# Start-up and second-projection scheduling: split attribute copy with an earlier start-table round trip, layernorm halves moved around the W0 reduction, ScalarE prologue reordered

A Trainium2 kernel in raw Bass, reviewed for correctness before it was run.

## The reference

~~~python
import numpy as np
import jax
import jax.numpy as jnp
def _softmax(x, axis=-1):
    return jax.nn.softmax(x, axis=axis)
def _gelu(x):
    return jax.nn.gelu(x, approximate=True)
def _silu(x):
    return jax.nn.silu(x)
def _sigmoid(x):
    return jax.nn.sigmoid(x)
def _layernorm(x, axis=-1, eps=1e-05):
    m = jnp.mean(x, axis=axis, keepdims=True)
    v = jnp.var(x, axis=axis, keepdims=True)
    return (x - m) / jnp.sqrt(v + eps)
def _scatter_add(tgt, idx, src, axis=0):
    return tgt.at[idx].add(src)
def _segment_sum(src, seg, n):
    return jax.ops.segment_sum(src, seg, n)
kernel_name = 'mk_gnn_preln_d4_gnn_r8_c9e156'
def setup_inputs(seed: int=0):
    np.random.seed(seed)
    _w = jnp.asarray
    def _rec_inputs():
        import jax
        import jax.numpy as jnp
        _gk = jax.random.key(seed)
        x = -0.000202 + 1 * jax.random.normal(jax.random.fold_in(_gk, 1), (6250, 64), jnp.float32)
        _s = jax.random.randint(jax.random.fold_in(_gk, 2), (100000,), 0, 6250, jnp.int32)
        _d = jax.random.randint(jax.random.fold_in(_gk, 3), (100000,), 0, 6250, jnp.int32)
        _loop = jnp.arange(6250, dtype=jnp.int32)
        src = jnp.concatenate([_s, _d, _loop])
        dst = jnp.concatenate([_d, _s, _loop])
        _o = jnp.argsort(dst, stable=True)
        src = src[_o]
        dst = dst[_o]
        edge_attr_8 = 0.000254156 + 0.999948 * jax.random.normal(jax.random.fold_in(_gk, 12), (206250, 8), jnp.float32)
        edge_type_16 = jax.random.randint(jax.random.fold_in(_gk, 14), (206250,), 0, 16, jnp.int32)
        edge_weight = jax.random.uniform(jax.random.fold_in(_gk, 15), (206250,), jnp.float32, 0.0, 1)
        return (x, src, dst, edge_attr_8, edge_type_16, edge_weight)
    x, src, dst, edge_attr_8, edge_type_16, edge_weight = _rec_inputs()
    def _L0_gnn_setup():
        import jax, jax.numpy as jnp
        import numpy as np
        N_NODES = 12500
        N_EDGES = 156250
        IN_DIM = 64
        OUT_DIM = 64
        N_BASES = 16
        L2_EPS = 1e-12
        key = jax.random.key(seed)
        ks = jax.random.split(key, 7)
        return {'x': jax.random.normal(ks[0], (N_NODES, IN_DIM), dtype=jnp.float32), 'edge_index': jax.random.randint(ks[1], (2, N_EDGES), 0, N_NODES, dtype=jnp.int64) if jax.config.jax_enable_x64 else jax.random.randint(ks[1], (2, N_EDGES), 0, N_NODES, dtype=jnp.int32), 'basis_msg_wt': jax.random.normal(ks[2], (IN_DIM, OUT_DIM, N_BASES), dtype=jnp.float32) * 0.1, 'basis_msg_bias': jax.random.normal(ks[3], (OUT_DIM, N_BASES), dtype=jnp.float32) * 0.1, 'basis_self_wt': jax.random.normal(ks[4], (IN_DIM, OUT_DIM, N_BASES), dtype=jnp.float32) * 0.1, 'basis_self_bias': jax.random.normal(ks[5], (OUT_DIM, N_BASES), dtype=jnp.float32) * 0.1, 'lin_comb': jax.random.normal(ks[6], (1, N_BASES), dtype=jnp.float32) * 0.1}
    _L0_gnn_all = _L0_gnn_setup()
    _L0_gnn_in = {k: v for k, v in _L0_gnn_all.items() if k in ('basis_msg_wt', 'basis_msg_bias', 'basis_self_wt', 'basis_self_bias', 'lin_comb')}
    del _L0_gnn_all
    def _L1_gnn_setup():
        import jax, jax.numpy as jnp
        import numpy as np
        N_NODES = 12500
        N_EDGES = 125000
        D_IN = 64
        D_OUT = 64
        N_RELS = 16
        key = jax.random.key(seed)
        k1, k2, k3, k4, k5 = jax.random.split(key, 5)
        feat = jax.random.normal(k1, (N_NODES, D_IN), dtype=jnp.float32)
        weight = jax.random.normal(k2, (N_RELS, D_IN, D_OUT), dtype=jnp.float32) * 0.05
        src = jax.random.randint(k3, (N_EDGES,), 0, N_NODES)
        dst = jax.random.randint(k4, (N_EDGES,), 0, N_NODES)
        etypes = jax.random.randint(k5, (N_EDGES,), 0, N_RELS)
        return {'feat': feat, 'weight': weight, 'src': src, 'dst': dst, 'etypes': etypes}
    _L1_gnn_all = _L1_gnn_setup()
    _L1_gnn_in = {k: v for k, v in _L1_gnn_all.items() if k in ('weight',)}
    del _L1_gnn_all
    def _L2_gnn_setup():
        import jax, jax.numpy as jnp
        import numpy as np
        N_NODES = 12500
        N_EDGES = 150000
        N_DIM = 64
        def _spmm(edge_vals, edge_index, x):
            dst, src = (edge_index[0], edge_index[1])
            msgs = edge_vals[:, None] * x[src]
            return jax.ops.segment_sum(msgs, dst, num_segments=x.shape[0])
        key = jax.random.key(seed)
        k1, k2, k3 = jax.random.split(key, 3)
        all_emb = jax.random.normal(k1, (N_NODES, N_DIM), dtype=jnp.float32) * 0.1
        edge_vals = jax.random.uniform(k2, (N_EDGES,), dtype=jnp.float32)
        edge_index = jax.random.randint(k3, (2, N_EDGES), 0, N_NODES, dtype=jnp.int64)
        return {'all_emb': all_emb, 'edge_vals': edge_vals, 'edge_index': edge_index, 'n_layers': 3}
    _L2_gnn_all = _L2_gnn_setup()
    _L2_gnn_in = {k: v for k, v in _L2_gnn_all.items() if k in ()}
    del _L2_gnn_all
    def _L3_gnn_setup():
        import jax, jax.numpy as jnp
        import numpy as np
        N = 12500
        E = 200000
        IN = 64
        OUT = 64
        ED = 8
        H1 = OUT
        H2 = OUT // 2
        NEG_SLOPE = 0.01
        key = jax.random.key(seed)
        ks = jax.random.split(key, 16)
        s = 0.05
        x = jax.random.normal(ks[0], (N, IN), dtype=jnp.float32)
        edge_index = jax.random.randint(ks[1], (2, E), 0, N, dtype=jnp.int64)
        edge_attr = jax.random.normal(ks[2], (E, ED), dtype=jnp.float32)
        W_src = jax.random.normal(ks[3], (OUT, IN), dtype=jnp.float32) * s
        b_src = jnp.zeros((OUT,), jnp.float32)
        W_tgt = jax.random.normal(ks[4], (OUT, IN), dtype=jnp.float32) * s
        b_tgt = jnp.zeros((OUT,), jnp.float32)
        W_edge = jax.random.normal(ks[5], (OUT, ED), dtype=jnp.float32) * s
        b_edge = jnp.zeros((OUT,), jnp.float32)
        W1 = jax.random.normal(ks[6], (H1, 3 * OUT), dtype=jnp.float32) * s
        b1 = jnp.zeros((H1,), jnp.float32)
        W2 = jax.random.normal(ks[7], (H2, H1), dtype=jnp.float32) * s
        b2 = jnp.zeros((H2,), jnp.float32)
        W3 = jax.random.normal(ks[8], (1, H2), dtype=jnp.float32) * s
        b3 = jnp.zeros((1,), jnp.float32)
        return dict(x=x, edge_index=edge_index, edge_attr=edge_attr, W_src=W_src, b_src=b_src, W_tgt=W_tgt, b_tgt=b_tgt, W_edge=W_edge, b_edge=b_edge, W1=W1, b1=b1, W2=W2, b2=b2, W3=W3, b3=b3)
    _L3_gnn_all = _L3_gnn_setup()
    _L3_gnn_in = {k: v for k, v in _L3_gnn_all.items() if k in ('W_src', 'b_src', 'W_tgt', 'b_tgt', 'W_edge', 'b_edge', 'W1', 'b1', 'W2', 'b2', 'W3', 'b3')}
    del _L3_gnn_all
    return {'x': x, 'src': src, 'dst': dst, 'edge_attr_8': edge_attr_8, 'edge_type_16': edge_type_16, 'edge_weight': edge_weight, 'L0_gnn_basis_msg_wt': _L0_gnn_in['basis_msg_wt'], 'L0_gnn_basis_msg_bias': _L0_gnn_in['basis_msg_bias'], 'L0_gnn_basis_self_wt': _L0_gnn_in['basis_self_wt'], 'L0_gnn_basis_self_bias': _L0_gnn_in['basis_self_bias'], 'L0_gnn_lin_comb': _L0_gnn_in['lin_comb'], 'L1_gnn_weight': _L1_gnn_in['weight'], 'L3_gnn_W_src': _L3_gnn_in['W_src'], 'L3_gnn_b_src': _L3_gnn_in['b_src'], 'L3_gnn_W_tgt': _L3_gnn_in['W_tgt'], 'L3_gnn_b_tgt': _L3_gnn_in['b_tgt'], 'L3_gnn_W_edge': _L3_gnn_in['W_edge'], 'L3_gnn_b_edge': _L3_gnn_in['b_edge'], 'L3_gnn_W1': _L3_gnn_in['W1'], 'L3_gnn_b1': _L3_gnn_in['b1'], 'L3_gnn_W2': _L3_gnn_in['W2'], 'L3_gnn_b2': _L3_gnn_in['b2'], 'L3_gnn_W3': _L3_gnn_in['W3'], 'L3_gnn_b3': _L3_gnn_in['b3']}
def reference(x, src, dst, edge_attr_8, edge_type_16, edge_weight, L0_gnn_basis_msg_wt, L0_gnn_basis_msg_bias, L0_gnn_basis_self_wt, L0_gnn_basis_self_bias, L0_gnn_lin_comb, L1_gnn_weight, L3_gnn_W_src, L3_gnn_b_src, L3_gnn_W_tgt, L3_gnn_b_tgt, L3_gnn_W_edge, L3_gnn_b_edge, L3_gnn_W1, L3_gnn_b1, L3_gnn_W2, L3_gnn_b2, L3_gnn_W3, L3_gnn_b3):
    import jax
    import jax.numpy as jnp
    def _L0_gnn_ref(x, edge_index, basis_msg_wt, basis_msg_bias, basis_self_wt, basis_self_bias, lin_comb):
        import jax, jax.numpy as jnp
        import numpy as np
        N_NODES = 12500
        N_EDGES = 156250
        IN_DIM = 64
        OUT_DIM = 64
        N_BASES = 16
        L2_EPS = 1e-12
        c = lin_comb[0]
        W_msg = jnp.einsum('iob,b->io', basis_msg_wt, c)
        b_msg = basis_msg_bias @ c
        W_self = jnp.einsum('iob,b->io', basis_self_wt, c)
        b_self = basis_self_bias @ c
        src, dst = (edge_index[0], edge_index[1])
        msg = x[src] @ W_msg + b_msg
        agg = jax.ops.segment_sum(msg, dst, num_segments=x.shape[0])
        x_self = x @ W_self + b_self
        out = agg + x_self
        norm = jnp.linalg.norm(out, axis=-1, keepdims=True)
        return out / jnp.maximum(norm, L2_EPS)
    def _L1_gnn_ref(feat, weight, src, dst, etypes):
        import jax, jax.numpy as jnp
        import numpy as np
        N_NODES = 12500
        N_EDGES = 125000
        D_IN = 64
        D_OUT = 64
        N_RELS = 16
        h = feat[src]
        n_rels = weight.shape[0]
        e, d_out = (h.shape[0], weight.shape[2])
        def step(m, rw):
            r, w_r = rw
            mask = jnp.where(etypes == r, 1.0, 0.0).astype(h.dtype)
            m = m + mask[:, None] * (h @ w_r)
            return (m, None)
        m0 = jnp.zeros((e, d_out), dtype=h.dtype)
        m, _ = jax.lax.scan(step, m0, (jnp.arange(n_rels), weight))
        out = jax.ops.segment_sum(m, dst, num_segments=feat.shape[0])
        return out
    def _L2_gnn_ref(all_emb, edge_vals, edge_index, n_layers):
        import jax, jax.numpy as jnp
        import numpy as np
        N_NODES = 12500
        N_EDGES = 150000
        N_DIM = 64
        def _spmm(edge_vals, edge_index, x):
            dst, src = (edge_index[0], edge_index[1])
            msgs = edge_vals[:, None] * x[src]
            return jax.ops.segment_sum(msgs, dst, num_segments=x.shape[0])
        emb = all_emb
        acc = all_emb
        for _ in range(n_layers):
            emb = _spmm(edge_vals, edge_index, emb)
            acc = acc + emb
        return acc / jnp.float32(n_layers + 1)
    def _L3_gnn_ref(x, edge_index, edge_attr, W_src, b_src, W_tgt, b_tgt, W_edge, b_edge, W1, b1, W2, b2, W3, b3):
        import jax, jax.numpy as jnp
        import numpy as np
        N = 12500
        E = 200000
        IN = 64
        OUT = 64
        ED = 8
        H1 = OUT
        H2 = OUT // 2
        NEG_SLOPE = 0.01
        src, tgt = (edge_index[0], edge_index[1])
        x_source = x @ W_src.T + b_src
        x_target = x @ W_tgt.T + b_tgt
        edge_trans = edge_attr @ W_edge.T + b_edge
        combined = jnp.concatenate([x_source[src], x_target[tgt], edge_trans], axis=1)
        h = jax.nn.leaky_relu(combined @ W1.T + b1, NEG_SLOPE)
        h = jax.nn.leaky_relu(h @ W2.T + b2, NEG_SLOPE)
        e = (h @ W3.T + b3)[:, 0]
        e = jax.nn.relu(e)
        msg = e[:, None] * x_source[src]
        out = jax.ops.segment_sum(msg, tgt, num_segments=x.shape[0])
        return out + x_target
    edge_index = jnp.stack([src, dst])
    h = jnp.maximum(_layernorm(x, axis=-1), 0.0)
    x = x + _L0_gnn_ref(h, edge_index, L0_gnn_basis_msg_wt, L0_gnn_basis_msg_bias, L0_gnn_basis_self_wt, L0_gnn_basis_self_bias, L0_gnn_lin_comb)
    h = jnp.maximum(_layernorm(x, axis=-1), 0.0)
    x = x + _L1_gnn_ref(h, L1_gnn_weight, src, dst, edge_type_16)
    h = jnp.maximum(_layernorm(x, axis=-1), 0.0)
    x = x + _L2_gnn_ref(h, edge_weight, edge_index, 3)
    h = jnp.maximum(_layernorm(x, axis=-1), 0.0)
    x = x + _L3_gnn_ref(h, edge_index, edge_attr_8, L3_gnn_W_src, L3_gnn_b_src, L3_gnn_W_tgt, L3_gnn_b_tgt, L3_gnn_W_edge, L3_gnn_b_edge, L3_gnn_W1, L3_gnn_b1, L3_gnn_W2, L3_gnn_b2, L3_gnn_W3, L3_gnn_b3)
    return x
_drawn_inputs = setup_inputs
def setup_inputs(seed=0):
    import zlib
    import numpy as np
    out = dict(_drawn_inputs(seed))
    spreads = {'L3_gnn_b_src': (0.0, 0.8),
     'L3_gnn_b_tgt': (0.0, 0.8),
     'L3_gnn_b_edge': (0.0, 0.8),
     'L3_gnn_b1': (0.0, 2.0),
     'L3_gnn_b2': (0.0, 2.0)}
    factors = {'edge_attr_8': 8.0,
     'L0_gnn_basis_self_wt': 8.0,
     'L0_gnn_basis_self_bias': 45.719,
     'L3_gnn_W_src': 8.0,
     'L3_gnn_W_tgt': 8.0,
     'L3_gnn_W_edge': 8.0,
     'L3_gnn_W1': 8.0,
     'L3_gnn_W2': 8.0,
     'L3_gnn_W3': 8.0}
    for name, (base, spread) in spreads.items():
        noise = np.random.default_rng([zlib.crc32(name.encode()), seed]).standard_normal(out[name].shape)
        drawn = base * np.exp(spread * noise) if base else spread * noise
        out[name] = jnp.asarray(drawn.astype(out[name].dtype))
    for name, factor in factors.items():
        out[name] = (out[name] * factor).astype(out[name].dtype)
    return out
~~~

## The kernel before

This version passed the check below.

Parts that the change does not touch are left out, as marked.

~~~python
from contextlib import ExitStack
import concourse.bass as bass
from concourse import mybir
F32 = mybir.dt.float32
I32 = mybir.dt.int32
I16 = mybir.dt.int16
ALU = mybir.AluOpType
ACT = mybir.ActivationFunctionType
AX = mybir.AxisListType
P = 128
LN_EPS = 1e-5
L2_EPS = 1e-12
NEG_SLOPE = 0.01
G = 8
R = 4
def gnn_kernel(nc, x, src, dst, edge_attr, etype, eweight, msg_wt, msg_b, self_wt, self_b, lin, rel_w,
               W_src, b_src, W_tgt, b_tgt, W_edge, b_edge, W1, b1, W2, b2, W3, b3, out):
    N, D = x.shape
    E = src.shape[0]
    EA = edge_attr.shape[1]
    NREL = rel_w.shape[0]
    NBASE = msg_wt.shape[2]
    H2 = W2.shape[0]
    NODE_BLOCKS = -(-N // P)
    BG = 4
    NJ = -(-NODE_BLOCKS // BG)
    NB = NJ * BG
    NP = NB * P
    TILES = -(-E // P)
    assert NJ % 2 == 1 and NJ >= 5
    NC = -(-(TILES + NODE_BLOCKS - 1) // P)
    STEPS = NC * P
    assert STEPS % (G * R) == 0 and D == 64 and G * EA == 64 and H2 == 32
    NG = STEPS // G
    PAD_DST = NODE_BLOCKS * P - 1
    assert PAD_DST >= N
    DA = D + 1
    NH = 3
    assert NC % 2 == 1 and NC >= 5
    assert NB * P + P < 2 ** 15
    LN_SPLIT = 3 * BG
    RW = (4 + EA) * P + 1
    NT = G
    ACC_ROWS = NP + P
    EDGE = 2
    with ExitStack() as ctx:
        def sb(name, shape, dt=F32):
            return ctx.enter_context(nc.sbuf_tensor(name, shape, dt))
        def sem(name):
            return ctx.enter_context(nc.semaphore(name))
        def dram(name, shape, dt=F32):
            return nc.dram_tensor(name, shape, dt).ap()
# ... lines 53 to 62 left out
        X = sb("X", [P, NB * D])
        H = sb("H", [P, NB * DA])
        pair = sb("pair", [P, 2, NB * D])
        TMP = pair[:, 0, :]
        AG = pair[:, 1, :]
# ... lines 68 to 82 left out
        S = sb("S", [P, 2, G, P])
        ST = sb("ST", [P, 2, G, P])
# ... lines 85 to 95 left out
        TO = sb("TO", [P, BG * NREL * D])
        HS = sb("HS", [P, 2, BG * DA])
        HT = sb("HT", [DA, 2, BG * P])
# ... lines 99 to 108 left out
        WR = sb("WR", [D, NREL * D])
# ... lines 110 to 119 left out
        W4 = sb("W4", [DA, 4 * D])
        We = sb("We", [EA, D])
        Web = sb("Web", [G * EA, G, D])
        b1c = sb("b1c", [P, 1])
        b1s = sb("b1s", [P, 1])
        b2c = sb("b2c", [2 * H2, 1])
        b3c = sb("b3c", [P, 1])
        dstI = TO[:, BG * D:BG * D + STEPS].bitcast(I32)
        srcI = TO[:, BG * D + STEPS:BG * D + 2 * STEPS].bitcast(I32)
        wI = wT[:].bitcast(I32)
        tyI = relT[:].bitcast(I32)
        rec_buf = (gat[:, 0:2, :].rearrange("p r f -> p (r f)"), S[:].rearrange("p h k n -> p (h k n)"))
        startB = rec_buf[0][:, 0:STEPS]
        blo = sb("blo", [P, NC])
        cnt = sb("cnt", [P, NC])
        edgeB = sb("edgeB", [P, 2, NC], I32)
        start = sb("start", [P, NC])
        q = sb("q", [P, NC])
        tot = sb("tot", [P, 1])
        tile_i = sb("tile_i", [P, NC], I32)
        tcol = sb("tcol", [P, 2], I32)
        nblk = sb("nblk", [P, 1])
        blkf = sb("blkf", [P, 1])
        blki = sb("blki", [P, 1], I32)
        fld = gat[:, 2, 0:4 * P]
        fld16 = gat[:, 2, 4 * P:5 * P].bitcast(I16).rearrange("p (t e) -> p t e", t=2)
        eo = gat[:, 3, :]
        ps = [ctx.enter_context(nc.psum_tensor(f"ps{i}", [P, 512], F32)) for i in range(8)]
        SEMS = """src_rows gathers_begun turns_begun zero_ok pool_const const_ok edges_in lin_in w_in w0_ok rel_in mlp_in mlp_const mlp_T mlp_Tc
            mlp_mm mlp_c web_in rec_out attr_out start_out start_in base_mm tcol_ok stair_f
            stair_T stair_e stair_out tiles_ok blk_in stair_done dve stair_d x_in ln_var ln_std ln_ok hs_ok
            hT_ps ht_ok proj_ps proj_mv nrm_in nrm_out tabs_zero hop_done hop_ST hop_M msg_ps msg_ok sum_ps rows_ok dup_ok sum_mv idx_ok mm_ok S_ok acc_ok
            esc_ok ST_ok aT_ps aT_ok pre_ps pre_ok h1_ps h1_sb h1_ok h2_ps h2_sb h2_ok e_ps ge_ok pass_ok out_in
# ... lines 153 to 163 left out
        def sum_buf(t):
            return AG if t == 0 else (TMP, gat[:].rearrange("p r f -> p (r f)")[:, 0:NB * D])[t % 2]
        def sum_sem(t):
            return 0 if t == 0 else 1 + t % 2
# ... lines 168 to 171 left out
        FULL = E // STEPS
        REST = E - FULL * STEPS
        NFULL = N // P
        PZ = next(u for u in range(1, 64) if ACC_ROWS % (P * u) == 0 and ACC_ROWS // (P * u) <= G)
        NREST = N - NFULL * P
        TF = E // P
        EREST = (E - TF * P) * EA
        assert 0 < EREST and STEPS - TF - 1 <= P and P * EA <= 2 * G * D
        def wait(eng, semaphore, value):
            if not isinstance(value, int) or value > 0:
# ... lines 182 to 187 left out
        def column_turns(eng, body):
            body(0, 0)
            with eng.Fori(0, (NC - 3) // 2) as i:
                for h in range(2):
                    body(i * 2 + (h + 1), 1 - h)
            body(NC - 2, 1)
            body(NC - 1, 0)
        @block.sync
        def _(sp):
            sp.wait_ge(s_["zero_ok"], 1)
            for dstb, a in ((dstI, dst), (srcI, src), (wI, eweight.bitcast(I32)), (tyI, etype)):
                sp.dma_start(dstb[0:FULL, :], a[0:FULL * STEPS].rearrange("(p j) -> p j", j=STEPS)).then_inc(s_["edges_in"], 16)
                sp.dma_start(dstb[FULL:FULL + 1, 0:REST], a[FULL * STEPS:E].rearrange("(p j) -> p j", p=1)).then_inc(s_["edges_in"], 16)
            sp.dma_start(Xv[:, 0:NFULL, :], x[0:NFULL * P, :].rearrange("(b p) f -> p b f", p=P)).then_inc(s_["x_in"], 16)
            sp.dma_start(Xv[0:NREST, NFULL, :], x[NFULL * P:N, :]).then_inc(s_["x_in"], 16)
            for half, (wt, bias) in enumerate(((msg_wt, msg_b), (self_wt, self_b))):
                wv = srcT if half == 0 else rowT
                sp.dma_start(wv[0:D, 0:D * NBASE].bitcast(F32), wt.rearrange("i o b -> i (o b)")).then_inc(s_["w_in"], 16)
                sp.dma_start(wv[D:DA, 0:D * NBASE].bitcast(F32), bias.rearrange("(u o) b -> u (o b)", u=1)).then_inc(s_["w_in"], 16)
            sp.dma_start(linB[:], lin.to_broadcast([DA, NBASE])).then_inc(s_["w_in"], 16)
            sp.dma_start(WR[:].rearrange("i (r o) -> i r o", r=NREL), rel_w.rearrange("r i o -> i r o")).then_inc(s_["rel_in"], 16)
            col = lambda a: a.rearrange("(p u) -> p u", u=1)
            sp.wait_ge(s_["zero_ok"], 2)
            for o, i in ((As[:, 0:D], W_src), (As[:, D:DA], col(b_src)), (At[:, 0:D], W_tgt), (At[:, D:DA], col(b_tgt)),
                         (Ae[:], W_edge), (be[:], col(b_edge)), (W1n[:], W1),
                         (W2n[0:H2, 0:D], W2), (W2n[H2:2 * H2, D:P], W2),
                         (W3n[0:1, 0:H2], W3), (W3n[1:2, H2:2 * H2], W3),
                         (b1s[0:D, :], col(b1)), (b1s[D:P, :], col(b1)), (b2c[0:H2, :], col(b2)), (b2c[H2:2 * H2, :], col(b2)),
                         (b3c[:], b3.rearrange("(u v) -> u v", u=1).to_broadcast([P, 1]))):
                sp.dma_start(o, i).then_inc(s_["mlp_in"], 16)
            attrs = rec_d[:, 4 * P:(4 + EA) * P]
            flat = edge_attr.bitcast(I32).rearrange("e a -> (e a)")
            sp.dma_start(attrs[0:TF, :], flat[0:TF * P * EA].rearrange("(t j) -> t j", j=P * EA)).then_inc(s_["rec_out"], 16)
            sp.dma_start(attrs[TF:TF + 1, 0:EREST], flat[TF * P * EA:E * EA].rearrange("(u j) -> u j", u=1)).then_inc(s_["rec_out"], 16)
            zeros = pre[:].rearrange("p h f -> p (h f)").bitcast(I32)
            sp.dma_start(attrs[TF:TF + 1, EREST:P * EA], zeros[0:1, 0:P * EA - EREST]).then_inc(s_["rec_out"], 16)
            sp.dma_start(attrs[TF + 1:STEPS, :], zeros[0:STEPS - TF - 1, 0:P * EA]).then_inc(s_["rec_out"], 16)
            sp.wait_ge(s_["src_rows"], 1)
            for f, b in enumerate((srcI, dstI, wI, tyI)):
                sp.dma_start(rec_d.rearrange("(p c) j -> p c j", c=NC)[:, :, f * P:(f + 1) * P],
                             b.rearrange("p (c j) -> p c j", j=P)).then_inc(s_["rec_out"], 16)
            sp.wait_ge(s_["tiles_ok"], 1)
            sp.dma_start(start_d.rearrange("(p c) -> p c", c=NC), start[:]).then_inc(s_["start_out"], 16)
            sp.dma_start(rec_d.rearrange("(p c) j -> p c j", c=NC)[:, :, RW - 1:RW], q[:].bitcast(I32).rearrange("p (c u) -> p c u", u=1),
                         allow_slow_non_contiguous=True).then_inc(s_["rec_out"], 16)
            sp.wait_ge(s_["start_out"], 16)
            sp.dma_start(startB, start_d.rearrange("(u s) -> u s", u=1).to_broadcast([P, STEPS])).then_inc(s_["start_in"], 16)
            def tables(n, tab, width):
                hb = BG // 2
                def group(j):
                    for h in range(2):
                        sp.wait_ge(s_["proj_mv"], (n * NJ + j) * BG + (h + 1) * hb)
                        if not isinstance(j, int):
                            sp.sem_inc(s_["turns_begun"], 1)
                        sp.dma_start(tab.rearrange("(p b) f -> p b f", p=P)[:, bass.ds(j * BG + h * hb, hb), :],
                                     TO[:, h * hb * width:(h + 1) * hb * width].rearrange("p (b f) -> p b f", f=width)).then_inc(tab_out[h], 16)
                turns(sp, NJ, group)
            tables(0, tab0, D)
            with sp.Fori(0, NC) as c:
                sp.wait_ge(s_["stair_f"], c + 1)
                sp.dma_start(rel_d[bass.ds(c * P, P), :], fld16[:, 1, :]).then_inc(s_["stair_out"], 16)
                sp.dma_start(src_d[bass.ds(c * P, P), :], fld16[:, 0, :]).then_inc(s_["stair_out"], 16)
                sp.dma_start(blk_d[bass.ds(c * P, P)].rearrange("(p u) -> p u", u=1), blki[:]).then_inc(s_["stair_out"], 16)
                sp.wait_ge(s_["stair_e"], c + 1)
                sp.dma_start(attr_s[bass.ds(c * (P // G), P // G), :, :].rearrange("g p m -> p g m"),
                             eo.rearrange("p (g m) -> p g m", m=G * EA)).then_inc(s_["attr_out"], 16)
            sp.wait_ge(s_["stair_out"], 48 * NC)
            sp.wait_ge(s_["attr_out"], 16 * NC)
            sp.dma_start(blkR[:], blk_d.rearrange("(u s) -> u s", u=1)).then_inc(s_["blk_in"], 16)
            for k in range(G):
                if k == 0:
                    sp.wait_ge(s_["mlp_c"], 3)
                sp.dma_start(Web[k * EA:(k + 1) * EA, k, :], We[:]).then_inc(s_["web_in"], 16)
            sp.wait_ge(s_["zero_ok"], 2)
            for m in range(NH):
                for t in range(NT):
                    sp.wait_ge(s_["mm_ok"], R + 1 + (m * NT + t) * ((NG - 2 * R) // (NH * NT)))
                    sp.dma_start(acc_d[m][t].rearrange("(p u b) f -> p u (b f)", p=P, u=PZ),
                                 pre[:, 0, 0:ACC_ROWS * D // (P * PZ)].rearrange("p (v w) -> p v w", v=1).to_broadcast([P, PZ, ACC_ROWS * D // (P * PZ)])).then_inc(s_["tabs_zero"], 16)
            tables(1, tab1, NREL * D)
            for h in range(2):
                sp.wait_ge(tab_out[h], 32 * NJ)
            for m in range(NH):
                def rows(i):
                    for r in range(R):
                        g = i * R + r
                        wait(sp, s_["hop_M"], m * NG + g - R + 1)
                        for t, tab in enumerate((rel_d, src_d)):
                            sp.dma_start(raw[:, r, t, :], tab[bass.ds(g * G, G), :].rearrange("(u k) e -> u (k e)", u=1)
                                         .to_broadcast([P, G * P])).then_inc(rows_in[r], 16)
                turns(sp, NG // R, rows)
                for h in range(2):
                    sp.wait_ge(scat_ok[h], (m + 1) * NG * 16 * (G // 2))
                sp.wait_ge(s_["hop_done"], m + 1)
                for t in range(NT):
                    for half in range(2):
                        if t >= 3:
                            sp.wait_ge(s_["sum_mv"], m * 2 * (NT - 1) + 2 * (t - 3) + half + 1)
                        blk0, blk1 = half * NB // 2, (half + 1) * NB // 2
                        sp.dma_start(sum_buf(t)[:, blk0 * D:blk1 * D].rearrange("p (b f) -> p b f", f=D),
                                     acc_d[m][t][0:NP, :].rearrange("(p b) f -> p b f", p=P)[:, blk0:blk1, :]).then_inc(sum_in[sum_sem(t)][half], 16)
            tables(2, tab3, 2 * D)
            sp.wait_ge(s_["proj_mv"], 3 * NJ * BG)
            def edge_rows(i):
                for r in range(R):
                    g = i * R + r
                    wait(sp, s_["ST_ok"], g - R + 1)
                    sp.dma_start(raw[:, r, 0, :], rel_d[bass.ds(g * G, G), :].rearrange("(u k) e -> u (k e)", u=1)
                                 .to_broadcast([P, G * P])).then_inc(rows_in[r], 16)
                    wait(sp, s_["aT_ps"], g - R + 1)
                    sp.dma_start(attrG[:, r, :], attr_s[bass.ds(g, 1), :, :].rearrange("g p m -> (g p) m")).then_inc(attr_in[r], 16)
            for h in range(2):
                sp.wait_ge(tab_out[h], 48 * NJ)
            turns(sp, NG // R, edge_rows)
            sp.wait_ge(s_["pass_ok"], 1)
            sp.dma_start(out[0:NFULL * P, :].rearrange("(b p) f -> p b f", p=P), Xv[:, 0:NFULL, :]).then_inc(s_["out_in"], 16)
            sp.dma_start(out[NFULL * P:N, :], Xv[0:NREST, NFULL, :]).then_inc(s_["out_in"], 16)
            sp.wait_ge(s_["out_in"], 32)
        @block.gpsimd
        def _(pool):
            pool.iota(iotaI[:], [[1, P]], base=0, channel_multiplier=0).then_inc(s_["pool_const"], 1)
            pool.iota(iotaPi[:], [[0, 1]], base=0, channel_multiplier=1).then_inc(s_["pool_const"], 1)
            pool.memset(ident[:], 0.0).then_inc(s_["pool_const"], 1)
            pool.memset(lower[:], 1.0).then_inc(s_["pool_const"], 1)
            pool.wait_ge(s_["pool_const"], 4)
            pool.affine_select(out=ident[:], in_=ident[:], compare_op=ALU.not_equal, fill=1.0, base=0,
                               pattern=[[-1, P]], channel_multiplier=1).then_inc(s_["pool_const"], 1)
            pool.affine_select(out=lower[:], in_=lower[:], compare_op=ALU.is_gt, fill=0.0, base=0,
                               pattern=[[1, P]], channel_multiplier=-1).then_inc(s_["pool_const"], 1)
            pool.iota(tile_i[:], [[P, NC]], base=0, channel_multiplier=1).then_inc(s_["pool_const"], 1)
            pool.wait_ge(s_["rec_out"], 16 * 9)
            def records(c, h):
                pool.wait_ge(s_["tcol_ok"], c + 1)
                if not isinstance(c, int):
                    pool.sem_inc(s_["gathers_begun"], 1)
                pool.indirect_dma_start(rec_buf[h][:, 0:RW].bitcast(I32), None, rec_d,
                                        bass.IndirectOffsetOnAxis(ap=tcol[:, h:h + 1], axis=0)).then_inc(stair_g[h], 16)
            column_turns(pool, records)
            def gathers(n, table, width):
                with pool.Fori(0, NG // R) as i:
                    for r in range(R):
                        pool.wait_ge(s_["idx_ok"], i * R + n * NG + r + 1)
                        pool.sem_inc(s_["gathers_begun"], 1)
                        for k in range(G):
                            pool.indirect_dma_start(gat[:, r, k * width:(k + 1) * width], None, table,
                                                    bass.IndirectOffsetOnAxis(ap=idx[:, r, k:k + 1], axis=0)).then_inc(gather_ok[r], 16)
            for h in range(2):
                pool.wait_ge(tab_out[h], 16 * NJ)
            pool.wait_ge(s_["attr_out"], 16 * NC)
            gathers(0, tab0, D)
            for h in range(2):
                pool.wait_ge(tab_out[h], 32 * NJ)
            gathers(1, tab1.rearrange("n (r f) -> (n r) f", f=D), D)
            pool.wait_ge(s_["tabs_zero"], 16 * NH * NT)
            for m in range(NH):
                def scatters(i):
                    for r in range(R):
                        g = i * R + r
                        pool.wait_ge(s_["rows_ok"], m * NG + g + 1)
                        if not isinstance(g, int):
                            pool.sem_inc(s_["gathers_begun"], 1)
                        for k in range(G):
                            if k % (G // 2) == 0:
                                h = k // (G // 2)
                                wait(pool, scat_ok[h], (m * NG + g) * 16 * (G // 2))
                                if not isinstance(g, int):
                                    pool.sem_inc(s_["gathers_begun"], 1)
                            pool.indirect_dma_start(acc_d[m][k], bass.IndirectOffsetOnAxis(ap=idx[:, r, k:k + 1], axis=0),
                                                    gat[:, r, k * D:(k + 1) * D], None, compute_op=ALU.add).then_inc(scat_ok[k // (G // 2)], 16)
                turns(pool, NG // R, scatters)
            for h in range(2):
                pool.wait_ge(tab_out[h], 48 * NJ)
            gathers(EDGE, tab3, 2 * D)
        @block.scalar
        def _(act):
            parts = [0]
            def std(blk0, blk1):
                parts[0] += 1
                act.wait_ge(s_["ln_var"], parts[0])
                act.activation(s3[:, blk0:blk1], s2[:, blk0:blk1], ACT.Sqrt).then_inc(s_["ln_std"], 1)
            def lengths(part, blk0, blk1):
                act.wait_ge(s_["nrm_in"], part)
                act.activation(s3[:, blk0:blk1], s2[:, blk0:blk1], ACT.Sqrt).then_inc(s_["nrm_out"], 1)
            std(0, LN_SPLIT)
            std(LN_SPLIT, NB)
            act.wait_ge(s_["mlp_T"], 1)
            act.copy(W1t[:], ps[0][0:D, 0:4 * D]).then_inc(s_["mlp_Tc"], 1)
            act.copy(W2t[:], ps[1][:, 0:2 * H2])
            act.copy(W3t[:], ps[1][0:2 * H2, P:P + 2]).then_inc(s_["mlp_Tc"], 2)
            act.wait_ge(s_["mlp_mm"], 1)
            act.wait_ge(s_["zero_ok"], 2)
            act.copy(W4[:], ps[2][0:DA, 0:4 * D]).then_inc(s_["mlp_c"], 1)
            act.activation(b1c[:], ps[3][:, 0:1], ACT.Identity, bias=b1s[:, 0:1]).then_inc(s_["mlp_c"], 1)
            act.copy(We[:], ps[3][0:EA, D:2 * D]).then_inc(s_["mlp_c"], 1)
            def turn(n, ln_parts):
                def stage(j, q):
                    wait(act, s_["hT_ps"], n * NJ + j - 1)
                    act.copy(HS[:, q, :], H[:, bass.ds(j * (BG * DA), BG * DA)]).then_inc(s_["hs_ok"], 1)
                def stationary(j, q):
                    act.wait_ge(s_["hT_ps"], n * NJ + j + 1)
                    wait(act, s_["proj_ps"], (n * NJ + j - 1) * BG)
                    act.copy(HT[:, q, :], ps[q][0:DA, :]).then_inc(s_["ht_ok"], 1)
                def move_pair(j, u):
                    if n != 1 or has_nodes(j, 2 * u):
                        wait(act, tab_out[u], (n * NJ + j) * 16)
# ... lines 393 to 410 left out
                            ins = act.copy(pair[:, t, cols].rearrange("p (b f) -> p b f", b=2), two[:, :, tw + t * D:tw + (t + 1) * D])
                    ins.then_inc(s_["proj_mv"], 2)
                def move(j):
                    move_pair(j, 0)
                    move_pair(j, 1)
                width = (2 * D, NREL * D, 4 * D)[n]
                act.wait_ge(s_["ln_ok"], ln_parts - 1)
                stage(0, 0)
                stage(1, 1)
                stationary(0, 0)
                stationary(1, 1)
                stage(2, 0)
                move_pair(0, 0)
                if n == 1:
                    lengths(2, LN_SPLIT, NB)
                elif n == 2:
                    std(LN_SPLIT, NB)
                move_pair(0, 1)
                if n == 1:
                    std(LN_SPLIT, NB)
                stationary(2, 0)
                act.wait_ge(s_["ln_ok"], ln_parts)
                stage(3, 1)
                move(1)
                stationary(3, 1)
                stage(4, 0)
                move(2)
                with act.Fori(1, (NJ - 3) // 2) as i:
                    for h in range(2):
                        stationary(i * 2 + (h + 2), h)
                        stage(i * 2 + (h + 3), 1 - h)
                        move(i * 2 + (h + 1))
                stationary(NJ - 1, 0)
                move(NJ - 2)
                move(NJ - 1)
            turn(0, 2)
            def attributes(c):
                act.wait_ge(s_["stair_T"], c + 1)
                wait(act, s_["attr_out"], c * 16)
                for hb in range(2):
                    o = eo.rearrange("p (s a) -> p a s", a=EA)[:, 4 * hb:4 * hb + 4, :]
                    ins = act.copy(o, ps[5 + hb][:].rearrange("p (a s) -> p a s", a=4))
                ins.then_inc(s_["stair_e"], 1)
            turns(act, NC, attributes)
            def indices(n, table):
                with act.Fori(0, NG // R) as i:
                    for r in range(R):
                        act.wait_ge(s_["mm_ok"], i * R + n * NG + r + 1)
                        act.copy(idx[:, r, :], table[:, bass.ds(i * (R * G) + r * G, G)]).then_inc(s_["idx_ok"], 1)
            act.wait_ge(s_["stair_done"], 1)
            indices(0, srcT)
            lengths(1, 0, LN_SPLIT)
            std(0, LN_SPLIT)
            turn(1, 4)
            indices(1, rowT)
            std(0, NB)
            for m in range(NH):
                def out_rows(i):
# ... lines 469 to 475 left out
                turns(act, NG // R, out_rows)
            std(0, LN_SPLIT)
            turn(2, 7)
            for r in range(R):
                act.wait_ge(s_["mm_ok"], EDGE * NG + r + 1)
                act.copy(idx[:, r, :], srcT[:, r * G:(r + 1) * G]).then_inc(s_["idx_ok"], 1)
            def attr_turn(g, h):
                act.wait_ge(s_["aT_ps"], g + 1)
                act.copy(attrT[:, h, :], ps[5 * h][0:G * EA, 0:P]).then_inc(s_["aT_ok"], 1)
            def edges(i):
                for r in range(R):
# ... lines 487 to 502 left out
        def _(pe):
            pe.wait_ge(s_["const_ok"], 1)
            pe.sem_inc(s_["mm_ok"], R)
            pe.wait_ge(s_["base_mm"], 1)
            pe.matmul(ps[7][:, 0:1], lower[:], tot[:], start=True, stop=True).then_inc(s_["base_mm"], 1)
            pe.wait_ge(s_["mlp_in"], 16 * 16)
            for k in range(4):
# ... lines 510 to 514 left out
            pe.wait_ge(s_["mlp_Tc"], 3)
            pe.matmul(ps[2][0:DA, D:2 * D], As[:], W1t[:, 0:D], start=True, stop=True)
            pe.matmul(ps[2][0:DA, 3 * D:4 * D], At[:], W1t[:, D:2 * D], start=True, stop=True)
            pe.matmul(ps[3][:, 0:1], W1t[:, 2 * D:4 * D], be[:], start=True, stop=True)
            pe.matmul(ps[3][0:EA, D:2 * D], Ae[:], W1t[:, 2 * D:3 * D], start=True, stop=True).then_inc(s_["mlp_mm"], 1)
            def project(n, w, width, k):
                def turn(j, q):
# ... lines 522 to 526 left out
                def products(j, q):
                    pe.wait_ge(s_["ht_ok"], n * NJ + j + 1)
                    for b in range(BG):
                        if width <= 256:
                            bank, c0 = 2 + b // 2, (b % 2) * width
                            if b % 2 == 0:
                                wait(pe, s_["proj_mv"], (n * NJ + j) * BG + b - 2)
                            ins = pe.matmul(ps[bank][:, c0:c0 + width], HT[0:k, q, b * P:(b + 1) * P], w[0:k, :], start=True, stop=True)
                        elif not has_nodes(j, b):
                            continue
                        else:
                            wait(pe, s_["proj_mv"], (n * NJ + j) * BG + b - 1)
                            for w0 in range(0, width, 512):
                                ins = pe.matmul(ps[2 + 2 * (b % 2) + w0 // 512][:], HT[0:k, q, b * P:(b + 1) * P], w[0:k, w0:w0 + 512],
                                                start=True, stop=True)
                        ins.then_inc(s_["proj_ps"], blocks_done(j, b) if width > 256 else 1)
                turn(0, 0)
# ... lines 544 to 576 left out
            column_turns(pe, columns)
            pe.wait_ge(s_["stair_e"], NC)
            pe.wait_ge(s_["stair_done"], 1)
            segment(0)
# ... lines 581 to 612 left out
            def attr_turn(g, i, r):
                pe.wait_ge(attr_in[r], (i + 1) * 16)
                if not isinstance(g, int):
                    pe.sem_inc(s_["turns_begun"], 1)
                pe.transpose(ps[5 * (r % 2)][0:G * EA, 0:P], attrG[:, r, :], ident[:]).then_inc(s_["aT_ps"], 1)
            def first_layer(g, h):
                pe.wait_ge(s_["ST_ok"], g + 1)
                pe.wait_ge(s_["aT_ok"], g + 1)
                spread(1, g, h, True).then_inc(s_["pre_ps"], 1)
            def third_layer(g):
                pe.wait_ge(s_["h2_ok"], g + 1)
                for k in range(G // 2):
                    ins = pe.matmul(ps[4][:, 2 * k:2 * k + 2], h2r[:, k * P:(k + 1) * P], W3t[:], start=True, stop=True)
                ins.then_inc(s_["e_ps"], 1)
            def segment_edges(g, r):
# ... lines 628 to 630 left out
                for k in range(G):
                    ins = pe.matmul(ps[6 + h][:, k * D:(k + 1) * D], S[:, h, k, :], gat[:, r, k * 2 * D:k * 2 * D + D],
                                    start=True, stop=True)
                ins.then_inc(s_["mm_ok"], 1)
            def edges(i):
                for r in range(R):
# ... lines 637 to 648 left out
                    pe.wait_ge(s_["h1_ok"], g + 1)
                    pe.matmul(ps[3][0:2 * H2, :], W2t[:], h1r[:], start=True, stop=True).then_inc(s_["h2_ps"], 1)
                    if not (isinstance(g, int) and g == 0):
                        segment_edges(g - 1, (r - 1) % R)
# ... lines 653 to 659 left out
        def _(dve):
# ... lines 661 to 665 left out
            def wide(a):
                return a[:].rearrange("p (b u) -> p b u", u=1).to_broadcast([P, NB, D])
            dve.memset(X[:], 0.0)
            dve.memset(dstI, PAD_DST)
# ... lines 670 to 685 left out
            dve.wait_ge(s_["edges_in"], 16 * 8)
            hi = TMP[:, 0:STEPS].bitcast(I32)
            dve.tensor_scalar(hi, srcI, 7, None, ALU.logical_shift_right)
            chain(dve.tensor_scalar(srcI, srcI, P - 1, None, ALU.bitwise_and))
            chain(dve.scalar_tensor_tensor(srcI, srcI, float(NB), hi, ALU.mult, ALU.add))
            dve.sem_inc(s_["src_rows"], 1)
            dv = dstI.rearrange("p (c j) -> p c j", j=P)
# ... lines 693 to 700 left out
            chain(dve.tensor_copy(start[:, 0:1], ps[7][:, 0:1]))
            for c in range(1, NC):
                chain(dve.tensor_tensor(start[:, c:c + 1], start[:, c - 1:c], cnt[:, c - 1:c], ALU.add))
            chain(dve.tensor_tensor(q[:], blo[:], start[:], ALU.subtract))
            dve.sem_inc(s_["tiles_ok"], 1)
            parts = [0]
            def layernorm(*bounds):
                for blk0, blk1 in zip(bounds, bounds[1:]):
                    parts[0] += 1
                    xb, hb, tb = Xv[:, blk0:blk1], Hv[:, blk0:blk1], TMPv[:, blk0:blk1]
                    t1, t2, t3 = s1[:, blk0:blk1], s2[:, blk0:blk1], s3[:, blk0:blk1]
                    per_row = t1.rearrange("p (b u) -> p b u", u=1).to_broadcast([P, blk1 - blk0, D])
                    chain(dve.tensor_reduce(t1, xb, AX.X, ALU.add))
                    chain(dve.tensor_scalar(t1, t1, 1.0 / D, None, ALU.mult))
                    chain(dve.tensor_tensor(hb, xb, per_row, ALU.subtract))
                    chain(dve.tensor_tensor(tb, hb, hb, ALU.mult))
                    chain(dve.tensor_reduce(t2, tb, AX.X, ALU.add))
                    chain(dve.tensor_scalar(t2, t2, 1.0 / D, LN_EPS, ALU.mult, ALU.add))
                    dve.sem_inc(s_["ln_var"], 1)
                    dve.wait_ge(s_["ln_std"], parts[0])
                    chain(dve.reciprocal(t1, t3))
                    chain(dve.scalar_tensor_tensor(hb, hb, 0.0, per_row, ALU.max, ALU.mult))
                    dve.sem_inc(s_["ln_ok"], 1)
            dve.wait_ge(s_["x_in"], 32)
            layernorm(0, LN_SPLIT, NB)
            dve.wait_ge(s_["w_in"], 16 * 5)
            for half, wv in enumerate((srcT, rowT)):
                v = wv[0:DA, 0:D * NBASE].bitcast(F32).rearrange("i (o b) -> i o b", b=NBASE)
                c3 = linB[:].rearrange("i (u b) -> i u b", u=1).to_broadcast([DA, D, NBASE])
                chain(dve.tensor_tensor(v, v, c3, ALU.mult))
                chain(dve.tensor_reduce(W0[:, half * D:(half + 1) * D], v, AX.X, ALU.add))
            dve.sem_inc(s_["w0_ok"], 1)
            dve.wait_ge(s_["start_in"], 16)
            first = [max(0, c * P - (NODE_BLOCKS - 1)) for c in range(NC)]
            wide_c = P + NODE_BLOCKS - 1
            begun = [TMP[:, c * wide_c:c * wide_c + (c + 1) * P - first[c]] for c in range(NC)]
            for c in range(NC):
                last = dve.tensor_scalar(begun[c], startB[:, first[c]:(c + 1) * P], stepN[:, c:c + 1], None, ALU.is_le)
            chain(last)
            for c in range(NC):
                last = dve.tensor_reduce(cnt[:, c:c + 1], begun[c], AX.X, ALU.add)
            chain(last)
            for c in range(NC):
                last = dve.tensor_scalar(tile_i[:, c:c + 1], cnt[:, c:c + 1], float(first[c] - 1), None, ALU.add)
            chain(last)
            def tiles_of(c, h):
                dve.tensor_copy(tcol[:, h:h + 1], tile_i[:, bass.ds(c, 1)]).then_inc(s_["tcol_ok"], 1)
            def columns(c, h):
                rec = rec_buf[h][:].bitcast(I32)
                dve.wait_ge(stair_g[h], (c + 2 - h) * 8)
                wait(dve, s_["stair_out"], c * 48)
                dve.tensor_tensor(blkf[:], rec_buf[h][:, RW - 1:RW], stepN[:, bass.ds(c, 1)], ALU.add)
                dve.tensor_copy(fld[:, 0:P], rec[:, 0:P])
                dve.tensor_copy(fld16[:, 0, :], rec[:, 0:P])
# ... lines 755 to 764 left out
                dve.wait_ge(s_["stair_T"], c + 1)
                if not (isinstance(c, int) and c >= NC - 2):
                    tiles_of(c + 2, h)
                dve.tensor_copy(srcT[:, bass.ds(c * P, P)], ps[4][:, 0:P])
# ... lines 769 to 776 left out
            def steps_of(t, g, width=P):
                return t[:, bass.ds(g * G, G)].rearrange("p (k u) -> p k u", u=1).to_broadcast([P, G, width])
            def steps_of1(t):
                return t[:].rearrange("p (k u) -> p k u", u=1).to_broadcast([P, G, D])
            nview = iotaN[:].rearrange("p (u n) -> p u n", u=1).to_broadcast([P, G, P])
            def one_hot(n, g, h):
                wait(dve, s_["mm_ok"], n * NG + g + (R - 1))
# ... lines 784 to 811 left out
            message_pass(0, AG)
            for part, (blk0, blk1) in enumerate(((0, LN_SPLIT), (LN_SPLIT, NB))):
                xb, ab, tb = Xv[:, blk0:blk1], AGv[:, blk0:blk1], TMPv[:, blk0:blk1]
                t1, t2, t3 = s1[:, blk0:blk1], s2[:, blk0:blk1], s3[:, blk0:blk1]
                per_row = t1.rearrange("p (b u) -> p b u", u=1).to_broadcast([P, blk1 - blk0, D])
                chain(dve.tensor_tensor(ab, ab, tb, ALU.add))
                chain(dve.tensor_tensor(tb, ab, ab, ALU.mult))
                chain(dve.tensor_reduce(t2, tb, AX.X, ALU.add))
                dve.sem_inc(s_["nrm_in"], 1)
                dve.wait_ge(s_["nrm_out"], part + 1)
                chain(dve.tensor_scalar(t1, t3, L2_EPS, None, ALU.max))
                chain(dve.reciprocal(t1, t1))
                chain(dve.tensor_tensor(ab, ab, per_row, ALU.mult))
                chain(dve.tensor_tensor(xb, xb, ab, ALU.add))
                layernorm(blk0, blk1)
            message_pass(1, X)
            finish(1, X)
            layernorm(0, NB)
            dve.wait_ge(s_["tabs_zero"], 16 * NH * NT)
            chain(dve.tensor_copy(AGv, Hv))
            mask = lower[:].rearrange("p (u n) -> p u n", u=1).to_broadcast([P, G, P])
            for m in range(NH):
                def spreader(g, i, r):
# ... lines 835 to 933 left out
_INS = ['x', 'src', 'dst', 'edge_attr_8', 'edge_type_16', 'edge_weight', 'L0_gnn_basis_msg_wt', 'L0_gnn_basis_msg_bias',
# ... lines 935 to 937 left out
def kernel(**inputs):
# ... lines 939 to 944 left out
    for name in _INS:
        a = _np.ascontiguousarray(inputs[name])
        arrays[f"in_{name}_dram"] = a
        args.append(nc.dram_tensor(f"in_{name}_dram", a.shape, _mybir.dt.from_np(a.dtype), kind="ExternalInput").ap())
    o = nc.dram_tensor("out_0_dram", inputs['x'].shape, _mybir.dt.float32, kind="ExternalOutput").ap()
# ... lines 950 to 953 left out
~~~

## The change

The change shortens the start of the kernel. The `start` table goes out to DRAM and back as `startB` between two halves of the large attribute copy. The first projection's weights are reduced right after the first layernorm part, and the second part follows. In the second projection ScalarE evacuates one more block pair before it turns to the square root that serves the next layernorm part.

~~~diff
--- before.py
+++ after.py
@@ -216,23 +216,25 @@
                          (b3c[:], b3.rearrange("(u v) -> u v", u=1).to_broadcast([P, 1]))):
                 sp.dma_start(o, i).then_inc(s_["mlp_in"], 16)
             attrs = rec_d[:, 4 * P:(4 + EA) * P]
             flat = edge_attr.bitcast(I32).rearrange("e a -> (e a)")
-            sp.dma_start(attrs[0:TF, :], flat[0:TF * P * EA].rearrange("(t j) -> t j", j=P * EA)).then_inc(s_["rec_out"], 16)
+            for t0, t1 in ((0, TF // 2), (TF // 2, TF)):
+                sp.dma_start(attrs[t0:t1, :], flat[t0 * P * EA:t1 * P * EA].rearrange("(t j) -> t j", j=P * EA)).then_inc(s_["rec_out"], 16)
+                if t0 == 0:
+                    sp.wait_ge(s_["tiles_ok"], 1)
+                    sp.dma_start(start_d.rearrange("(p c) -> p c", c=NC), start[:]).then_inc(s_["start_out"], 16)
+                    sp.wait_ge(s_["start_out"], 16)
+                    sp.dma_start(startB, start_d.rearrange("(u s) -> u s", u=1).to_broadcast([P, STEPS])).then_inc(s_["start_in"], 16)
             sp.dma_start(attrs[TF:TF + 1, 0:EREST], flat[TF * P * EA:E * EA].rearrange("(u j) -> u j", u=1)).then_inc(s_["rec_out"], 16)
             zeros = pre[:].rearrange("p h f -> p (h f)").bitcast(I32)
             sp.dma_start(attrs[TF:TF + 1, EREST:P * EA], zeros[0:1, 0:P * EA - EREST]).then_inc(s_["rec_out"], 16)
             sp.dma_start(attrs[TF + 1:STEPS, :], zeros[0:STEPS - TF - 1, 0:P * EA]).then_inc(s_["rec_out"], 16)
+            sp.dma_start(rec_d.rearrange("(p c) j -> p c j", c=NC)[:, :, RW - 1:RW], q[:].bitcast(I32).rearrange("p (c u) -> p c u", u=1),
+                         allow_slow_non_contiguous=True).then_inc(s_["rec_out"], 16)
             sp.wait_ge(s_["src_rows"], 1)
             for f, b in enumerate((srcI, dstI, wI, tyI)):
                 sp.dma_start(rec_d.rearrange("(p c) j -> p c j", c=NC)[:, :, f * P:(f + 1) * P],
                              b.rearrange("p (c j) -> p c j", j=P)).then_inc(s_["rec_out"], 16)
-            sp.wait_ge(s_["tiles_ok"], 1)
-            sp.dma_start(start_d.rearrange("(p c) -> p c", c=NC), start[:]).then_inc(s_["start_out"], 16)
-            sp.dma_start(rec_d.rearrange("(p c) j -> p c j", c=NC)[:, :, RW - 1:RW], q[:].bitcast(I32).rearrange("p (c u) -> p c u", u=1),
-                         allow_slow_non_contiguous=True).then_inc(s_["rec_out"], 16)
-            sp.wait_ge(s_["start_out"], 16)
-            sp.dma_start(startB, start_d.rearrange("(u s) -> u s", u=1).to_broadcast([P, STEPS])).then_inc(s_["start_in"], 16)
             def tables(n, tab, width):
                 hb = BG // 2
                 def group(j):
                     for h in range(2):
@@ -314,9 +316,9 @@
                                pattern=[[-1, P]], channel_multiplier=1).then_inc(s_["pool_const"], 1)
             pool.affine_select(out=lower[:], in_=lower[:], compare_op=ALU.is_gt, fill=0.0, base=0,
                                pattern=[[1, P]], channel_multiplier=-1).then_inc(s_["pool_const"], 1)
             pool.iota(tile_i[:], [[P, NC]], base=0, channel_multiplier=1).then_inc(s_["pool_const"], 1)
-            pool.wait_ge(s_["rec_out"], 16 * 9)
+            pool.wait_ge(s_["rec_out"], 16 * 10)
             def records(c, h):
                 pool.wait_ge(s_["tcol_ok"], c + 1)
                 if not isinstance(c, int):
                     pool.sem_inc(s_["gathers_begun"], 1)
@@ -368,9 +370,8 @@
             def lengths(part, blk0, blk1):
                 act.wait_ge(s_["nrm_in"], part)
                 act.activation(s3[:, blk0:blk1], s2[:, blk0:blk1], ACT.Sqrt).then_inc(s_["nrm_out"], 1)
             std(0, LN_SPLIT)
-            std(LN_SPLIT, NB)
             act.wait_ge(s_["mlp_T"], 1)
             act.copy(W1t[:], ps[0][0:D, 0:4 * D]).then_inc(s_["mlp_Tc"], 1)
             act.copy(W2t[:], ps[1][:, 0:2 * H2])
             act.copy(W3t[:], ps[1][0:2 * H2, P:P + 2]).then_inc(s_["mlp_Tc"], 2)
@@ -425,14 +426,17 @@
                     lengths(2, LN_SPLIT, NB)
                 elif n == 2:
                     std(LN_SPLIT, NB)
                 move_pair(0, 1)
+                stationary(2, 0)
                 if n == 1:
+                    move_pair(1, 0)
                     std(LN_SPLIT, NB)
-                stationary(2, 0)
                 act.wait_ge(s_["ln_ok"], ln_parts)
                 stage(3, 1)
-                move(1)
+                if n != 1:
+                    move_pair(1, 0)
+                move_pair(1, 1)
                 stationary(3, 1)
                 stage(4, 0)
                 move(2)
                 with act.Fori(1, (NJ - 3) // 2) as i:
@@ -442,8 +446,9 @@
                         move(i * 2 + (h + 1))
                 stationary(NJ - 1, 0)
                 move(NJ - 2)
                 move(NJ - 1)
+            std(LN_SPLIT, NB)
             turn(0, 2)
             def attributes(c):
                 act.wait_ge(s_["stair_T"], c + 1)
                 wait(act, s_["attr_out"], c * 16)
@@ -721,16 +726,17 @@
                     chain(dve.reciprocal(t1, t3))
                     chain(dve.scalar_tensor_tensor(hb, hb, 0.0, per_row, ALU.max, ALU.mult))
                     dve.sem_inc(s_["ln_ok"], 1)
             dve.wait_ge(s_["x_in"], 32)
-            layernorm(0, LN_SPLIT, NB)
+            layernorm(0, LN_SPLIT)
             dve.wait_ge(s_["w_in"], 16 * 5)
             for half, wv in enumerate((srcT, rowT)):
                 v = wv[0:DA, 0:D * NBASE].bitcast(F32).rearrange("i (o b) -> i o b", b=NBASE)
                 c3 = linB[:].rearrange("i (u b) -> i u b", u=1).to_broadcast([DA, D, NBASE])
                 chain(dve.tensor_tensor(v, v, c3, ALU.mult))
                 chain(dve.tensor_reduce(W0[:, half * D:(half + 1) * D], v, AX.X, ALU.add))
             dve.sem_inc(s_["w0_ok"], 1)
+            layernorm(LN_SPLIT, NB)
             dve.wait_ge(s_["start_in"], 16)
             first = [max(0, c * P - (NODE_BLOCKS - 1)) for c in range(NC)]
             wide_c = P + NODE_BLOCKS - 1
             begun = [TMP[:, c * wide_c:c * wide_c + (c + 1) * P - first[c]] for c in range(NC)]
~~~

## The check

The check is the build for the chip, then a run in the instruction-level simulator with its race detector on. The run must end, and the outputs must be finite and agree with the reference within bounds. The ways it can end:

A. it passes
B. a data race: two accesses to the same memory (SBUF, PSUM or DRAM) that nothing orders, a PSUM bank conflict among them
C. a semaphore race: a wait that different increments can meet, or an increment or clear that is not ordered with a wait and can change what the wait sees
D. deadlock or hang: instructions wait on each other for ever, whether the build finds the cycle, the simulator stops, or the run times out
E. NaN or inf turns up in an output or on the way
F. wrong values: finite, but they differ from the reference by more than the check allows
G. a read of memory that was never written or still holds another tile's data, or an access out of bounds
H. the build refuses the kernel: no space, an operand or instruction that the hardware rules do not allow, or a check of the builder such as low-precision accumulation
I. the chip stops the program with an error

## The review, before the run

Sizes: NODE_BLOCKS=49, NJ=13, NB=52, NC=13, STEPS=1664, TF=1611, LN_SPLIT=12 blocks (three groups).

**`rec_out`.** There are now two attribute halves, the partial row, two zero fills, the `q` column and four fields. That makes ten DMAs, or 160, and the pool waits for `16 * 10`, the full total. The halves are rows 0:805 and 805:1611, with matching slices of `flat`. Attributes (columns 512:1536), fields (0:512) and `q` (1536) are disjoint in `rec_d`.

**Early `start` round trip.** `start` and `q` are complete before `tiles_ok`, and SP waits for it before reading either. The DRAM write and read of `start_d` are separated by `sp.wait_ge(s_["start_out"], 16)`. `startB` lies in `gat[:, 0:2]`. The DVE reads it after `start_in`, and the record gather overwrites it only after `tcol_ok`, as before.

**SP blocking on `tiles_ok`.** The DVE needs `edges_in` and the `base_mm` exchange with PE to get there. SP has already issued the edge, x, weight and MLP loads. No visible step before `tiles_ok` needs a later SP instruction.

**Layernorm order.** The DVE runs part 1, W0, `w0_ok`, part 2, then `begun`. ScalarE runs `std` 1, the MLP copies, `std` 2, then `turn(0, 2)`. The `parts` counters pair up on both sides: 1 and 2 here, 3 and 4 around the second projection, then 5, 6 and 7. The MLP chain needs `mlp_in` and `zero_ok`, neither of which depends on part 2, so part 2 cannot close a cycle with `std` 2. W0 needs only `w_in`, which SP issued earlier.

**H and TMP overlap.** Part 2 writes H and TMP blocks 12..51. Meanwhile `turn(0, 2)` may stage groups 0..2 (blocks 0..11), so the two are disjoint in H. Group 3 is staged only after `ln_ok` reaches 2. `begun` scratch covers TMP[0:2288]. It follows `w0_ok` in both versions. `std` 2 is already issued before `turn(0, 2)`, so ScalarE does not block itself.

**Second projection, the least trusted place.** For n=1, `stationary(2, 0)` and `move_pair(1, 0)` now precede `std(LN_SPLIT, NB)` and `stage(3, 1)`.
- `stationary(2, 0)` needs `proj_ps` ≥ 14·4 = 56, all of group 0. Blocks 2 and 3 of group 0 need `proj_mv` ≥ 53 and 54, which `move_pair(0, 0)` supplies.
- `move_pair(1, 0)` needs `tab_out[0]` ≥ 14·16. SP's group 0 store supplies it once `proj_mv` reaches 54.
- It also needs the first two products of group 1. Those wait for `ht_ok` ≥ 15, given by `stationary(1, 1)`, and `proj_mv` ≥ 55 and 56, given by `move_pair(0, 1)`.
- None of these needs `ln_std` 4 or `ln_ok` 4.

The one open point is PE's issue order after `turn(0, 0)`, which is omitted. If PE transposed group 3 before multiplying group 1, it would wait for `stage(3, 1)`, which now sits behind `move_pair(1, 0)`, and the engines would lock. The pipeline's shape (transposes one group ahead of products, `stationary(j+1)` paired with `move(j)`, a lone leading `turn(0, 0)`) points to turn(2), products(1), turn(3), which is safe.

**n=0 and n=2.** The order is unchanged: `move_pair(1, 0)` and `move_pair(1, 1)` still follow `stage(3, 1)`.

**PSUM.** `stationary` reads banks 0 and 1, and the n=1 products use 2..5, with the same `hT_ps`, `ht_ok`, `proj_ps` and `proj_mv` guards. No bank gains an unguarded reader.

**Numerics.** The same operations run on the same operands. No new buffer is read, and the reads that move earlier still follow their writes (`tiles_ok`, `start_out`, `start_in`), so there is no new uninitialised read.

Chances: A 0.86, B 0.04, C 0.02, D 0.05, E 0.005, F 0.01, G 0.005, H 0.005, I 0.005.

Forecast: A

## The result

The version passed the check.

## Which parts matter

Each of these was run through the same check:

- the change without its part at lines 220 to 220 (from `sp.dma_start(attrs[0:TF, :], flat[0:TF * P * EA].rearrange("(t j) -> t`) of the kernel before: failed with a data race ("RaceCondition: Single-core race (core 0) / WRITE(q) without proper synchronization with prior op READ(q) that updates rec_out to 80, but this WRITE only waited on rec_out >= 0. The prior op is SDMA packets on HWDGE queue of SP (qSPDynamicHW) engines 0,1,2,3,4,5,6,7,8,9,10,11,12,13,14,15 (#36 on engine 0). / Prior Instruction I-90 :  SP DMACopy out=[dt.int32@rec_d_set+1536:[[1537, 1664], [1, 1], [1, 1]]] in=[dt.int32@q_set:[[13, 128], [1, 13], [1, 1]]] queue=qSPDynamicHW mode=Copy oob_is_err=True cce_op=AluOpType.bypass single_packet=False ant_dge_precook")
- the change without its part at lines 225 to 234 (from `sp.wait_ge(s_["src_rows"], 1)`) of the kernel before: failed with a data race ("RaceCondition: Single-core race (core 0) / WRITE(start_d) without proper synchronization with prior op READ(start_d) that updates start_in to 16, but this WRITE only waited on start_in >= 0. Both are SDMA packets (numbered per (queue, engine) ring, over the whole run, in the order their producers registered them): prior is packets on HWDGE queue of SP (qSPDynamicHW) engines 0,1,2,3,4,5,6,7,8,9,10,11,12,13,14,15 (#34 on engine 0); current is packets on HWDGE queue of SP (qSPDynamicHW) engines 0,1,2,3,4,5,6,7,8,9,10,11,12,13,14,15 (#43 on engine 0): the tw")
- the change without its part at lines 318 to 318 (from `pool.wait_ge(s_["rec_out"], 16 * 9)`) of the kernel before: failed with a semaphore race ("SemaphoreRace: Pool (I-761) waits for semaphore $118 rec_out >= 144, which can be met by SP (I-86) (incremented it to 16), SP (I-91) (incremented it to 32), SP (I-92) (incremented it to 48), SP (I-93) (incremented it to 64), SP (I-94) (incremented it to 80), SP (I-95) (incremented it to 96), SP (I-97) (incremented it to 112), SP (I-98) (incremented it to 128), SP (I-99) (incremented it to 144) and also by SP (I-91) (incremented it to 32), SP (I-92) (incremented it to 48), SP (I-93) (incremented it to 64), SP (I-94) (incremented it to 80), SP (I-95) (incr")

## Why

**The `start` round trip.** DVE finishes `q` with `chain(dve.tensor_tensor(q[:], blo[:], start[:], ALU.subtract))`, then raises `tiles_ok`. SP's new `sp.wait_ge(s_["tiles_ok"], 1)` sits between the two attribute halves. It therefore precedes the `start` store and, by SP program order, the `q` copy further down.

The run without the split block shows what that wait carries. There the `q` copy has no `tiles_ok` wait in front of it. The detector reports "WRITE(q) without proper synchronization with prior op READ(q) that updates rec_out to 80". Eighty is the fifth DMA: one attribute copy, the partial row, two zero fills, then `q`.

**One round trip only.** `sp.wait_ge(s_["start_out"], 16)` separates the write of `start_d` from its read. With the old tail also kept, `start_d` is written a second time. That write waits on nothing that follows the first read, and the run reports a race on `start_d`: the write had waited only on `start_in >= 0`. Removing the old tail is thus part of correctness.

**`rec_out` total.** Ten DMAs now raise it by 16 each: two halves, the partial row, two zero fills, `q` and four fields. The pool waits for `16 * 10`. With `16 * 9` left in place the tool reports a semaphore race, because different sets of nine DMAs can reach 144.

**The field copies move later.** They are now issued after the `tiles_ok` and `start_out` waits, so their sources stay in use longer. `dstI` and `srcI` lie in `TO` from column `BG * D` = 256 upwards. The first table's stores take `TO` from columns 0..255 (`width` = 64, four blocks), so the shown use of `TO` there stays clear of them.

**Layernorm halves.** ScalarE's calls still meet DVE's parts in order: 1 and 2 at the start, 3 and 4 around the second projection, then 5, 6 and 7. DVE's part 2 waits for `ln_std` 2, which ScalarE gives after its MLP copies. Those copies need SP, PE and `zero_ok` 2, none of which waits for part 2 in the shown code. Had `std(LN_SPLIT, NB)` been placed after `turn(0, 2)`, ScalarE would wait inside the turn at `act.wait_ge(s_["ln_ok"], ln_parts)` for 2 while DVE waited for `ln_std` 2. That slip was not run.

**Second projection.** `move_pair(1, 0)` now stands before the root and `stage(3, 1)`.
- It needs 14 stores on `tab_out[0]`. SP issues the fourteenth at `proj_mv` 54, which `move_pair(0, 0)` reaches.
- The products it reads wait for `proj_mv` 55 and 56 and `ht_ok` 15. `move_pair(0, 1)` and `stationary(1, 1)` supply these.

The remaining question was whether PE transposes group 3 before it multiplies group 1. The pass excludes that order as a cause of a hang here, though PE's lines are left out.

**Not settled.** No shown run leaves out the ScalarE or DVE parts, so their role rests on the counts and the pass. Where the first projection's copies go, against the `begun` scratch in TMP, lies in omitted lines. The pass reports no race there.

## On a chip

No chip run and no timing is shown, so whether the earlier round trip shortens the start is open. The DMA page of the Trainium skill says transfers under 512 bytes are done as read-modify-write, and the `q` copy writes single 4-byte words beside attribute columns that may still be in flight; the page does not say neighbouring bytes are at risk, and nothing shown tests it.

## The review in hindsight

The forecast was right. Two steps decided it. The first was counting ten `rec_out` DMAs against `16 * 10`. The second was the remark that SP waits for `tiles_ok` "before reading either" `start` or `q`. Two of the three runs with parts left out fail at these places; the third, with the old tail kept, fails on `start_d`.

The arithmetic for the second projection (`proj_ps` 56, `proj_mv` 53 to 56, `tab_out[0]` 14·16) holds. The review also named the PE order there as the one open point, which the pass resolved.

One gap is real. It checked that the regions of `rec_d` are disjoint on the write side, but did not follow the field copies' sources, which are now read later. `dstI` and `srcI` are views of `TO`, which ScalarE also fills for the first table. The offsets `BG * D` against `h * hb * width` close it for those two as far as the shown lines go, but the review never says so. It also did not mention that the old tail's removal was needed for `start_d`.

## What to carry to other kernels

When one DMA on a counted semaphore is split in two, raise every wait on the total: a stale smaller count can be met by different sets of DMAs, as the run with `16 * 9` showed. When a store and reload are moved earlier, move the wait that guards their sources with them and delete the old copy. A leftover second store may have no order against the first reload, as here. For transfers that end up later, check who next writes the buffers they read from.
